# A change to a kernel

A Trainium2 kernel in raw Bass. Each change is traced through the code before it is run; then its result is given, and at the end why.

## The inputs

From the reference program:

~~~python
kernel_name = 'mk_metaformer_d1_conv_nchw128_348d61'
_drawn_inputs = setup_inputs
def setup_inputs(seed: int = 0):
    np.random.seed(seed)
    _w = jnp.asarray
    def _rec_inputs():
        import jax
        import jax.numpy as jnp
        _gk = jax.random.key(seed)
        x = -0.000125 + 0.9999 * jax.random.normal(jax.random.fold_in(_gk, 1), (16, 128, 128, 128), jnp.float32)
        return x
    x = _rec_inputs()
    def _L0_conv_setup():
        import jax, jax.numpy as jnp
        import numpy as np
        HEADS = 4
        DIM_HEAD = 32
        DIM = 128
        HIDDEN = HEADS * DIM_HEAD
        key = jax.random.key(seed)
        k1, k2, k3, k4 = jax.random.split(key, 4)
        b, c, h, w = (16, DIM, 128, 128)
        x = jax.random.normal(k1, (b, c, h, w), dtype=jnp.float32)
        w_qkv = jax.random.normal(k2, (HIDDEN * 3, DIM), dtype=jnp.float32) * (1.0 / np.sqrt(DIM))
        w_out = jax.random.normal(k3, (DIM, HIDDEN), dtype=jnp.float32) * (1.0 / np.sqrt(HIDDEN))
        b_out = jax.random.normal(k4, (DIM,), dtype=jnp.float32) * 0.01
        g = jnp.ones((DIM,), dtype=jnp.float32)
        return {'x': x, 'w_qkv': w_qkv, 'w_out': w_out, 'b_out': b_out, 'g': g}
    _L0_conv_all = _L0_conv_setup()
    _L0_conv_in = {k: v for k, v in _L0_conv_all.items() if k in ('w_qkv', 'w_out', 'b_out', 'g', )}
    del _L0_conv_all
    def _L0_ffn_setup():
        import jax, jax.numpy as jnp
        import numpy as np
        BN_EPS = 1e-05
        key = jax.random.key(seed)
        k1, k2, k3 = jax.random.split(key, 3)
        B, T, I, H = (64, 2048, 128, 128)
        x = jax.random.normal(k1, (B, T, I), dtype=jnp.float32)
        W = jax.random.normal(k2, (H, I), dtype=jnp.float32) * (1.0 / np.sqrt(I))
        V = jnp.linalg.qr(jax.random.normal(k3, (H, H), dtype=jnp.float32))[0]
        gamma = jnp.ones((H,), dtype=jnp.float32)
        beta = jnp.zeros((H,), dtype=jnp.float32)
        return {'x': x, 'W': W, 'V': V, 'gamma': gamma, 'beta': beta}
    _L0_ffn_all = _L0_ffn_setup()
    _L0_ffn_in = {k: v for k, v in _L0_ffn_all.items() if k in ('W', 'V', 'gamma', 'beta', )}
    del _L0_ffn_all
    return {
        "x": x,
        "L0_conv_w_qkv": _L0_conv_in["w_qkv"],
        "L0_conv_w_out": _L0_conv_in["w_out"],
        "L0_conv_b_out": _L0_conv_in["b_out"],
        "L0_conv_g": _L0_conv_in["g"],
        "L0_ffn_W": _L0_ffn_in["W"],
        "L0_ffn_V": _L0_ffn_in["V"],
        "L0_ffn_gamma": _L0_ffn_in["gamma"],
        "L0_ffn_beta": _L0_ffn_in["beta"],
    }
def setup_inputs(seed=0):
    import zlib
    import numpy as np
    out = dict(_drawn_inputs(seed))
    spreads = {'L0_conv_g': (1.0, 0.2), 'L0_ffn_gamma': (1.0, 0.6), 'L0_ffn_beta': (0.0, 0.556)}
    factors = {'L0_conv_w_qkv': 8.0, 'L0_conv_w_out': 8.0}
    for name, (base, spread) in spreads.items():
        noise = np.random.default_rng([zlib.crc32(name.encode()), seed]).standard_normal(out[name].shape)
        drawn = base * np.exp(spread * noise) if base else spread * noise
        out[name] = jnp.asarray(drawn.astype(out[name].dtype))
    for name, factor in factors.items():
        out[name] = (out[name] * factor).astype(out[name].dtype)
    return out
~~~

## The kernel

This version passes the check below. Parts that the changes do not touch are left out, as marked.

~~~python
import numpy as np
import concourse.bass as bass
from concourse import mybir
from contextlib import ExitStack
F32 = mybir.dt.float32
BF16 = mybir.dt.bfloat16
I32 = mybir.dt.int32
ALU = mybir.AluOpType
ACT = mybir.ActivationFunctionType
AX = mybir.AxisListType.X
C = 128
HEADS = 4
DH = C // HEADS
CH = 512
TL = CH // 128
SEG = 1024
SG = 4
ST = CH // SG
T = 64
GS = 4
NG = T // GS
WARM = NG // 2
RING = 2
CONTRACT = 1.01
HEAD = 8
FIRST = 16
D = 7
def build(nc, x, w_qkv, w_out, b_out, g, W, V, gamma, beta, out):
    B, _, N = x.shape
    NC = N // CH
    J = N // SEG
    NB = SEG // T
    COLS = B * J
    CC = COLS // 2
    XP = 1
    IPM = SEG // ST
    TOK = B * N
    assert J % SG == 0 and IPM % 4 == 0 and ST % T == 0 and SG % XP == 0 and NB % 2 == 0 and CC * GS <= 512
    assert 3 * NG <= C and WARM % 2 == 0
    assert NC > FIRST + 8 and NC % 8 == 0 and B >= 4 and B % 2 == 0
    x1_s = nc.dram_tensor("x1_scratch", (NB, C, COLS, T), F32).ap()
    r_s = nc.dram_tensor("r_scratch", (3, NB, XP, T, COLS // XP), BF16).ap()
    x_v = x.rearrange("b c (m s n) -> b c m s n", s=SG, n=SEG)
    with ExitStack() as ctx:
        def sem(name):
            return ctx.enter_context(nc.semaphore(name))
        def sb(name, shape, dt=F32, stack=ctx):
            return stack.enter_context(nc.sbuf_tensor(name, shape, dt))
        bank = [ctx.enter_context(nc.psum_tensor(f"bank{i}", [C, 512], F32)) for i in range(8)]
        ident = sb("ident", [C, C])
        VT = sb("VT", [C, C])
        WzT = sb("WzT", [C, C])
        zbias = sb("zbias", [C, 1])
        r_all = sb("r_all", [C, TOK // C])
        pick = sb("pick", [C, NG, C], BF16)
        r_t = [sb(f"r_t{p}", [C, XP, GS, COLS // XP], BF16) for p in range(2)]
        y = [sb(f"y{c}", [C, RING, GS, CC]) for c in range(2)]
        y_start = [sb(f"y_start{c}", [C, CC]) for c in range(2)]
        n_sweeps = sb("n_sweeps", [1, 1], I32)
        w_in, ident_ok = sem("w_in"), sem("ident_ok")
        wT_ps, cert = sem("wT_ps"), sem("cert")
        wT_sb, setup, setup_pool, dve_chain = (sem(s) for s in ("wT_sb", "setup", "setup_pool", "dve_chain"))
# ... lines 63 to 72 left out
        q_in = [sem(f"q_in{i}") for i in range(4)]
        o_ps, o_sq, o_sum, o_var, o_rstd, o_nrm, on_ps, x1_sb, x1T_ps, s_bn, s_mv, s_var, s_rstd, gram_ps, s_kept, thT_sb = (
            sem(s) for s in ("o_ps", "o_sq", "o_sum", "o_var", "o_rstd", "o_nrm", "on_ps", "x1_sb", "x1T_ps", "s_bn", "s_mv", "s_var",
                             "s_rstd", "gram_ps", "s_kept", "thT_sb"))
        W_mid, qkv_mid = sem("W_mid"), sem("qkv_mid")
        x1_st = [sem(f"x1_st{i}") for i in range(4)]
        r_perm, r_split, r_st, r_zero, pick_ok = (sem(s) for s in ("r_perm", "r_split", "r_st", "r_zero", "pick_ok"))
        bn_c, bn_ps, bn_var, bn_veps, bn_rstd, bn_w, bn_wps, bn_done = (
            sem(s) for s in ("bn_c", "bn_ps", "bn_var", "bn_veps", "bn_rstd", "bn_w", "bn_wps", "bn_done"))
        settled = {e.engine: sem(f"settled_{n}") for n, e in (("sp", nc.sync), ("pool", nc.gpsimd), ("dve", nc.vector))}
        r_in = [sem(f"r_in{p}") for p in range(2)]
        x1_in = [sem(f"x1_in{p}") for p in range(2)]
        out_st = [sem(f"out_st{p}") for p in range(2)]
        start_ok = [sem(f"start_ok{c}") for c in range(2)]
        r_ps = [sem(f"r_ps{c}") for c in range(2)]
        th_ok = [sem(f"th_ok{c}") for c in range(2)]
        z_done = [sem(f"z_done{c}") for c in range(2)]
        pre_ps = [sem(f"pre_ps{c}") for c in range(2)]
        y_sb = [sem(f"y_sb{c}") for c in range(2)]
        slot_free = [sem(f"slot_free{c}") for c in range(2)]
        a = ExitStack()
        def sa(name, shape, dt=F32):
            return sb(name, shape, dt, a)
        wqkv_in = sa("wqkv_in", [C, 3, C])
# ... lines 97 to 104 left out
        WT = sa("WT", [C, C])
        head_mask = sa("head_mask", [C, C])
        tmp = sa("tmp", [C, C])
        small = sa("small", [C, 16])
        cert_row = sa("cert_row", [1, 4])
        minus_half = sa("minus_half", [C, TL])
        veps = sa("veps", [C, 3, TL])
        zeros = sa("zeros", [C, 2 * (C + 1)])
        rP = sa("rP", [C, IPM, COLS])
        rS = sa("rS", [C, 3, IPM, COLS], BF16)
        cov = sa("cov", [C, C + 1])
        Wz = sa("Wz", [C, C])
        xin = sa("xin", [C, 4, CH])
        bn6 = sa("bn6", [C, TL, 6])
        mv = sa("mv", [C, 2, TL, 2])
        rstd = sa("rstd", [C, 2, TL])
# ... lines 121 to 128 left out
        GT = sa("GT", [C, C])
        ctxT = sa("ctxT", [C, C])
        MT = sa("MT", [C, C])
# ... lines 132 to 154 left out
        def settle(eng):
            eng.sem_inc(settled[eng.engine], 1)
        class Step:
            def __init__(self, b, s, k=None, last=B):
                self.b, self.s, self.k, self.last = b, s, k, last
            def has(self, lag):
                if not isinstance(self.b, int):
                    assert 2 * NC + self.s >= lag
                    return True
                n, end = self.b * NC + self.s - lag, (B if lag < NC else self.last) * NC
                if self.k is not None:
                    assert (0 <= n) == (0 <= n + NC - 1 - self.s) and (n < end) == (n + NC - 1 - self.s < end)
                return 0 <= n < end
            def upto(self, lag):
                return self.b * NC + (0 if self.k is None else self.k * 4) + self.s - lag + 1
            def slot(self, lag, ring):
                return (self.s - lag) % ring
            def in_slot(self, lag, ring):
                return self.b * (NC // ring) + (0 if self.k is None else self.k * (4 // ring)) + (self.s - lag) // ring + 1
            def in_image(self, lag):
                return (self.s - lag) % NC if self.k is None else self.k * 4 + (self.s - lag)
            def at(self, s):
                return self.k is None and self.s == s and (not isinstance(self.b, int) or 1 <= self.b <= B)
        A2 = NC + D
        TAIL = D + 5
        class Tail(Step):
            def __init__(self, s, k=None):
                super().__init__(B - 1, s, k)
            def has(self, lag):
                if self.k is not None:
                    assert lag <= self.s < self.s + NC - HEAD
                return 0 <= self.s - lag < NC
        def images(eng, step, tail):
            def image(b, first):
                for s in range(first):
                    step(Step(b, s, None, B - 1))
                with eng.Fori(0, (NC - first) // 4) as k:
                    for s in range(first, first + 4):
                        step(Step(b, s, k, B - 1))
            image(0, FIRST)
            image(1, FIRST)
            with eng.Fori(2, B - 1) as b:
                image(b, HEAD)
            image(B - 1, FIRST)
            for s in range(D):
                step(Step(B, s, None, B - 1))
            for s in range(HEAD):
                if s < 5:
                    step(Step(B, D + s, None, B - 1))
                tail(Tail(s))
            with eng.Fori(0, (NC - HEAD) // 4) as k:
                for s in range(HEAD, HEAD + 4):
                    tail(Tail(s, k))
            for s in range(NC, NC + 6):
                tail(Tail(s))
        def store_r(eng, half):
            dst = r_s.rearrange("e (i k) x t q -> e k t i (x q)", k=ST // T)
            for e in range(3):
                eng.wait_ge(r_split, e + 1)
                for k in range(half, ST // T, 2):
                    eng.dma_start(dst[e, k], rS[k * T:(k + 1) * T, e]).then_inc(r_st, 16)
        a.close()
        x1_t = [sb("x1_t0", [C, COLS, T])]
        if COLS * T < 10240:
            sb("gap", [C, 10240 - COLS * T])
        x1_t.append(sb("x1_t1", [C, COLS, T]))
        th_t = [sb(f"th_t{c}", [C, 2, GS, CC]) for c in range(2)]
        z_b = [[bank[1], bank[2]], [bank[3], bank[4]]]
        r_b = [bank[5], bank[6]]
        out_v = out.rearrange("b c (j k t) -> k c b j t", k=NB, t=T)
        SWEEP = NB * NG
        y0 = [yb[:].rearrange("p (x b j) -> p x b j", x=XP, j=J // XP) for yb in y_start]
        def load_x1(sp, blk, p):
            sp.dma_start(x1_t[p][:], x1_s[bass.ds(blk, 1)].rearrange("o c s t -> (o c) s t")).then_inc(x1_in[p], 16)
        def scan_dma(sp):
            def load_r(blk, p):
                src = r_s[:, bass.ds(blk, 1)].rearrange("e o x (g u) q -> e g (o x) (u q)", u=GS)
                for e in range(3):
                    sp.dma_start(r_t[p][e * NG:(e + 1) * NG].rearrange("g x u q -> g x (u q)"), src[e]).then_inc(r_in[p], 16)
            sp.wait_ge(bn_done, 1)
            sp.wait_ge(r_zero, 2)
            load_r(NB - 1, 1)
            sweeps = sp.value_load(n_sweeps[0:1, 0:1], min_val=1, max_val=J)
            with sp.Fori(0, sweeps) as w:
                def loads(blk, p, used, stored):
                    if used is not None:
                        for c in range(2):
                            sp.wait_ge(th_ok[c], used)
                            settle(sp)
                    load_r(blk, p)
                    if stored is not None:
                        sp.wait_ge(out_st[p], stored)
                        settle(sp)
                    load_x1(sp, blk, p)
                def store(blk, p):
                    for c in range(2):
                        sp.wait_ge(slot_free[c], w * SWEEP + blk * NG + NG + RING)
                        settle(sp)
                    src = x1_t[p][:].rearrange("c (b j) t -> c b j t", j=J)
                    for b in range(B):
                        sp.dma_start(out_v[bass.ds(blk, 1), :, b].rearrange("o c j t -> (o c) j t"), src[:, b]).then_inc(out_st[p], 16)
                stores = w * (NB // 2)
                loads(0, 0, None, None)
                loads(1, 1, w * SWEEP + WARM, None)
                with sp.Fori(0, (NB - 2) // 2) as k:
                    for p in range(2):
                        store(2 * k + p, p)
                        loads(2 * k + 2 + p, p, w * SWEEP + WARM + (2 * k + p + 1) * NG, (stores + k + 1) * 16 * B)
                for p in range(2):
                    store(NB - 2 + p, p)
                for p in range(2):
                    sp.wait_ge(out_st[p], (stores + NB // 2) * 16 * B)
                    settle(sp)
        def scan_tensor(pe):
            def block_steps(group, p, loaded, start, ahead, skip=0):
                n = NG - skip
                def r_piece(g, c):
                    q, h = (p, g + skip) if g < n else (1 - p, g - n)
                    if g in (0, n) and c == 0:
                        pe.wait_ge(r_in[q], 48 * (loaded if q == p else loaded + 1 - p))
                    if not isinstance(group, int) or group + g > 0:
                        pe.wait_ge(th_ok[c], group + g)
                    pe.matmul(r_b[c][:, 0:GS * CC], pick[:, h], r_t[q][:, :, :, c * (CC // XP):(c + 1) * (CC // XP)]
                              .rearrange("e x u q -> e u x q"), start=True, stop=True).then_inc(r_ps[c], 1)
                def z_piece(g, u, c):
                    if u == 0:
                        pe.wait_ge(th_ok[c], group + g + 1)
                    i = pe.matmul(z_b[c][g % 2][:, u * CC:(u + 1) * CC], WzT[:], th_t[c][:, g % 2, u, :],
                                  start=(u == 0), stop=False, skip_group_check=True)
                    if u == GS - 1:
                        i.then_inc(z_done[c], 1)
                if start is not None:
                    for g in range(2):
                        for c in range(2):
                            r_piece(g, c)
                        if g == 0:
                            for u in range(GS):
                                for c in range(2):
                                    z_piece(0, u, c)
                for g in range(n):
                    for u in range(GS):
                        for c in range(2):
                            if g == 0 and u == 0 and start is not None:
                                pe.wait_ge(start_ok[c], start)
                                last = y_start[c][:]
                            else:
                                pe.wait_ge(y_sb[c], (group + g) * GS + u)
                                last = y[c][:, (g if u else g - 1) % RING, (u - 1) % GS, :]
                            pe.matmul(z_b[c][g % 2][:, u * CC:(u + 1) * CC], VT[:], last, start=False, stop=(u == GS - 1),
                                      skip_group_check=True).then_inc(pre_ps[c], 1)
                            if g + 1 < n:
                                z_piece(g + 1, u, c)
                            if u == 1 and (g + 2 < n or ahead and g + 2 == n):
                                r_piece(g + 2, c)
                if ahead:
                    for u in range(GS):
                        for c in range(2):
                            z_piece(n, u, c)
                    for c in range(2):
                        r_piece(n + 1, c)
            block_steps(0, 1, 1, 1, False, NG - WARM)
            sweeps = pe.value_load(n_sweeps[0:1, 0:1], min_val=1, max_val=J)
            with pe.Fori(0, sweeps) as w:
                half = w * (NB // 2)
                first = w * SWEEP + WARM
                block_steps(first, 0, half + 1, w + 2, True)
                with pe.Fori(0, NB // 2 - 1) as k:
                    for i in range(2):
                        block_steps(first + (2 * k + 1 + i) * NG, 1 - i, half + k + 2, None, True)
                block_steps(first + (NB - 1) * NG, 1, half + NB // 2 + 1, None, False)
        def scan_scalar(act):
            def block_steps(group, used, n=NG):
                for g in range(n):
                    for u in range(GS):
                        for c in range(2):
                            act.wait_ge(pre_ps[c], (group + g) * GS + u + 1)
                            if u == 0 and used is not None:
                                act.wait_ge(slot_free[c], used + g + 1)
                            act.activation(y[c][:, g % RING, u, :], z_b[c][g % 2][:, u * CC:(u + 1) * CC], ACT.Sigmoid,
                                           bias=zbias[:]).then_inc(y_sb[c], 1)
            act.wait_ge(bn_done, 1)
            block_steps(0, None, WARM)
            sweeps = act.value_load(n_sweeps[0:1, 0:1], min_val=1, max_val=J)
            with act.Fori(0, sweeps) as w:
                with act.Fori(0, NB) as k:
                    block_steps(w * SWEEP + k * NG + WARM, w * SWEEP + k * NG)
        def scan_vector(dve):
            def block_steps(group, p, loaded, first, ahead, skip=0):
                n = NG - skip
                def scale(g, c):
                    q, h = (p, g + skip) if g < n else (1 - p, g - n)
                    if g in (0, n) and c == 0:
                        dve.wait_ge(x1_in[q], 16 * (loaded if q == p else loaded + 1 - p))
                    dve.wait_ge(r_ps[c], group + g + 1)
                    if not isinstance(group, int) or group + g > 1:
                        dve.wait_ge(z_done[c], group + g - 1)
                    dve.tensor_tensor(th_t[c][:, g % 2].rearrange("p u (x q) -> p u x q", x=XP),
                                      x1_t[q][:, c * CC:(c + 1) * CC, h * GS:(h + 1) * GS].rearrange("p (q x) u -> p u x q", x=XP),
                                      r_b[c][:, 0:GS * CC].rearrange("p (u x q) -> p u x q", u=GS, x=XP),
                                      ALU.mult).then_inc(th_ok[c], 1)
                if first:
                    for g in range(2):
                        for c in range(2):
                            scale(g, c)
                for g in range(n):
                    if g + 2 < n or ahead and g == n - 1:
                        for c in range(2):
                            scale(min(g + 2, n), c)
                if ahead:
                    for c in range(2):
                        scale(n + 1, c)
            for c in range(2):
                dve.memset(y_start[c][:], 0.0).then_inc(start_ok[c], 1)
                dve.sem_inc(slot_free[c], RING)
            block_steps(0, 1, 1, True, False, NG - WARM)
            sweeps = dve.value_load(n_sweeps[0:1, 0:1], min_val=1, max_val=J)
            with dve.Fori(0, sweeps) as w:
                half = w * (NB // 2)
                start = w * SWEEP + WARM
                for c in range(2):
                    dve.wait_ge(y_sb[c], start * GS)
                    ends = y[c][:, RING - 1, GS - 1, :].rearrange("p (x b j) -> p x b j", x=XP, j=J // XP)
                    for x in range(1, XP):
                        dve.tensor_copy(y0[c][:, x], ends[:, x - 1])
                    dve.tensor_copy(y0[c][:, 0, :, 1:J // XP], ends[:, XP - 1, :, 0:J // XP - 1]).then_inc(start_ok[c], 1)
                block_steps(start, 0, half + 1, True, True)
                with dve.Fori(0, NB // 2 - 1) as k:
                    for i in range(2):
                        block_steps(start + (2 * k + 1 + i) * NG, 1 - i, half + k + 2, False, True)
                block_steps(start + (NB - 1) * NG, 1, half + NB // 2 + 1, False, False)
        def scan_pool(pool):
            def block_adds(group, p):
                for g in range(NG):
                    for c in range(2):
# ... lines 389 to 400 left out
        def _(sp):
# ... lines 402 to 425 left out
            def image(b, steps):
                for s in range(steps):
                    S = Step(b, s)
# ... lines 429 to 450 left out
            image(B, NC)
            image(B + 1, TAIL)
            for u in range(4):
                sp.wait_ge(x1_st[u], B * (NC // 4) * 16 * (ST // T))
            sp.wait_ge(gram_ps, B * NC)
            load_x1(sp, NB - 1, 1)
            store_r(sp, 0)
            sp.wait_ge(r_st, 3 * (ST // T) * 16)
            scan_dma(sp)
        @block.tensor
        def _(pe):
            pe.wait_ge(w_in, 8 * 16)
            pe.wait_ge(ident_ok, 1)
            pe.wait_ge(qkv_mid, 1)
            srcs = [wqkv_in[:, 0, :], wqkv_in[:, 1, :], wqkv_in[:, 2, :], wout_in[:]]
            for i, s in enumerate(srcs):
                pe.transpose(bank[1][:, i * C:(i + 1) * C], s, ident[:]).then_inc(wT_ps, 1)
            pe.wait_ge(W_mid, 1)
            for i, s in enumerate([W_in[:], V_in[:]]):
                pe.transpose(bank[2][:, i * C:(i + 1) * C], s, ident[:]).then_inc(wT_ps, 1)
            pe.wait_ge(wT_sb, 6)
            pe.matmul(bank[3][:, 0:C], VT[:], VT[:], start=True, stop=True).then_inc(wT_ps, 1)
            pe.wait_ge(cert, 1)
            pe.transpose(bank[3][0:1, C:2 * C], small[:, 0:1], ident[:]).then_inc(wT_ps, 1)
            pe.matmul(bank[0][:, 0:2 * (C + 1)], zeros[:, 0:C], zeros[:], start=True, stop=False, skip_group_check=True)
            pe.wait_ge(setup, 1)
# ... lines 477 to 575 left out
            def tail(S):
                if S.has(0):
                    pe.wait_ge(q_in[S.slot(0, 4)], 16 * S.in_slot(0, 4))
                    if S.k is None and S.s < 2:
                        pe.wait_ge(m_sb, B)
                        pe.wait_ge(o_nrm, (B - 1) * NC)
                        pe.wait_ge(ek_sb, B * NC)
                    else:
                        pe.wait_ge(o_nrm, S.upto(2))
                    for t in range(TL):
                        i = pe.matmul(o_t[S.slot(0, 2)][:, tile(t)], qin[:, S.slot(0, 4), tile(t)], MT[:], start=True, stop=True)
                    i.then_inc(o_ps, 1)
                if S.has(2):
                    pe.wait_ge(o_nrm, S.upto(2))
                    pe.wait_ge(x1_sb, S.upto(3))
                    if S.k is None and S.s == 2:
                        pe.wait_ge(qh_sb, B * NC)
                    for t in range(TL):
                        i = pe.transpose(oq_b[:, tile(t)], onT[:, S.slot(2, 2), tile(t)], ident[:])
                    i.then_inc(on_ps, 1)
                if S.has(3):
                    pe.wait_ge(x1_sb, S.upto(3))
                    if S.k is None and S.s < 5:
                        pe.wait_ge(thT_sb, (B - 1) * NC)
                    else:
                        pe.wait_ge(thT_sb, S.upto(5))
                    for t in range(TL):
                        i = pe.transpose(x1T_t[S.slot(3, 2)][:, tile(t)], x1o[:, S.slot(3, 4), tile(t)], ident[:])
                    i.then_inc(x1T_ps, 1)
                if S.has(5):
                    pe.wait_ge(thT_sb, S.upto(5))
                    for t in range(TL):
                        i = pe.matmul(gram, thT[:, S.slot(5, 2), t, 0:C], thT[:, S.slot(5, 2), t, :], start=False, stop=False,
                                      skip_group_check=True)
                    i.then_inc(gram_ps, 1)
            images(pe, step, tail)
            pe.wait_ge(bn_c, 1)
            pe.matmul(bank[1][:, 0:C + 1], WT[:], cov[:], start=True, stop=True).then_inc(bn_ps, 1)
            pe.wait_ge(bn_w, 1)
            pe.transpose(bank[2][:, 0:C], Wz[:], ident[:]).then_inc(bn_wps, 1)
            pe.wait_ge(bn_done, 1)
            pe.wait_ge(pick_ok, 4)
            scan_tensor(pe)
        @block.scalar
        def _(act):
            act.wait_ge(wT_ps, 6)
            for i, d in enumerate([WqT[:], WkT[:], WvT[:], WoT[:]]):
                act.copy(d, bank[1][:, i * C:(i + 1) * C]).then_inc(wT_sb, 1)
            for i, d in enumerate([WT[:], VT[:]]):
                act.copy(d, bank[2][:, i * C:(i + 1) * C]).then_inc(wT_sb, 1)
            def step(S):
                if S.has(2):
                    act.wait_ge(xh_ps, S.upto(2))
                    if S.has(4):
                        act.wait_ge(q_ps, S.upto(4))
                    act.copy(xh[:, S.slot(2, 2), :], kx_b[:]).then_inc(xh_sb, 1)
                if S.at(4):
                    act.wait_ge(gT_ps, S.b)
                    act.copy(GT[:], q_b[:, 0:C]).then_inc(gT_sb, 1)
                if S.has(A2):
                    act.wait_ge(o_ps, S.upto(A2))
# ... lines 637 to 680 left out
                if S.has(2):
                    if S.has(6):
                        act.wait_ge(g_res, S.upto(6))
                    a4, p = S.slot(2, 4), S.slot(2, 2)
                    act.activation(alpha[:, a4:a4 + 1], nmax[:, 1 - p:2 - p], ACT.Exp, bias=nmax[:, p:p + 1], scale=-1.0).then_inc(al_sb, 1)
            def tail(S):
                if S.has(5):
                    p = S.slot(5, 2)
                    act.wait_ge(s_rstd, S.upto(5))
                    act.wait_ge(gram_ps, S.upto(7))
                    for t in range(TL):
                        i = act.activation(thT[:, p, t, 0:C], x1T_t[p][:, t * C:(t + 1) * C], ACT.Copy, scale=srstd[:, p, t:t + 1])
                    i.then_inc(thT_sb, 1)
                if S.has(0):
                    p = S.slot(0, 2)
                    act.wait_ge(o_ps, S.upto(0))
                    act.wait_ge(o_sum, S.upto(2))
                    act.activation(sq[:, p, :], o_t[p][:], ACT.Square).then_inc(o_sq, 1)
                if S.has(1):
                    p = S.slot(1, 2)
                    act.wait_ge(o_rstd, S.upto(1))
                    act.wait_ge(on_ps, S.upto(3))
                    for t in range(TL):
                        i = act.activation(onT[:, p, t * C:(t + 1) * C], o_t[p][:, t * C:(t + 1) * C], ACT.Copy,
                                           scale=orstd[:, p, t:t + 1])
                    i.then_inc(o_nrm, 1)
            images(act, step, tail)
            store_r(act, 1)
            scan_scalar(act)
        @block.gpsimd
        def _(pool):
            pool.memset(minus_half[:], -0.5)
            pool.memset(ident[:], 0.0).then_inc(setup_pool, 1)
            pool.wait_ge(setup_pool, 1)
            pool.affine_select(out=ident[:], in_=ident[:], compare_op=ALU.not_equal, fill=1.0, base=0,
                               pattern=[[-1, C]], channel_multiplier=1).then_inc(ident_ok, 1)
            pool.memset(pick[:], 0.0).then_inc(pick_ok, 1)
            for e in range(3):
                pool.wait_ge(pick_ok, e + 1)
                pool.affine_select(out=pick[:], in_=pick[:], compare_op=ALU.not_equal, fill=1.0, base=-NG * e,
                                   pattern=[[-1, NG], [0, C]], channel_multiplier=1).then_inc(pick_ok, 1)
            def step(S):
                if S.has(A2 + 3):
                    p = S.slot(A2 + 3, 2)
                    pool.wait_ge(s_mv, S.upto(A2 + 3))
                    if S.has(A2 + 4):
                        pool.wait_ge(s_rstd, S.upto(A2 + 4))
                    settle(pool)
                    pool.tensor_scalar(veps[:, 2, :], smv[:, p, :, 1], 1e-5, None, ALU.add).then_inc(s_var, 1)
                    if S.has(A2 + 5):
                        pool.wait_ge(thT_sb, S.upto(A2 + 5))
                        pool.wait_ge(s_kept, S.upto(A2 + 5))
                    pool.wait_ge(s_var, S.upto(A2 + 3))
                    pool.tensor_tensor(srstd[:, p, :], veps[:, 2, :], minus_half[:], ALU.pow).then_inc(s_rstd, 1)
                if S.has(4):
# ... lines 736 to 738 left out
                    pool.tensor_tensor(qhT[:, S.slot(4, 2), :].rearrange("q (h d) -> q h d", d=DH),
                                       qs[:, S.slot(4, 4), :].rearrange("q (h d) -> q h d", d=DH),
                                       q_inv[:, S.slot(4, 2), :].unsqueeze(2).to_broadcast([C, TL * HEADS, DH]),
                                       ALU.mult).then_inc(q_nrm, 1)
                if S.has(A2):
                    p = S.slot(A2, 2)
# ... lines 745 to 775 left out
            def tail(S):
                if S.has(4):
                    p = S.slot(4, 2)
                    pool.wait_ge(s_mv, S.upto(4))
                    pool.wait_ge(s_rstd, S.upto(5))
                    settle(pool)
                    pool.tensor_scalar(veps[:, 2, :], smv[:, p, :, 1], 1e-5, None, ALU.add).then_inc(s_var, 1)
                    pool.wait_ge(thT_sb, S.upto(6))
                    pool.wait_ge(s_kept, S.upto(6))
                    pool.wait_ge(s_var, S.upto(4))
                    pool.tensor_tensor(srstd[:, p, :], veps[:, 2, :], minus_half[:], ALU.pow).then_inc(s_rstd, 1)
                if S.has(0):
                    p = S.slot(0, 2)
                    pool.wait_ge(o_sum, S.upto(0))
                    pool.wait_ge(o_rstd, S.upto(1))
                    settle(pool)
                    pool.tensor_scalar(veps[:, 1, :], ssq[:, p, :], 1.0 / C, 1e-5, ALU.mult, ALU.add).then_inc(o_var, 1)
                    pool.wait_ge(o_nrm, S.upto(2))
                    pool.wait_ge(o_var, S.upto(0))
                    pool.tensor_tensor(orstd[:, p, :], veps[:, 1, :], minus_half[:], ALU.pow).then_inc(o_rstd, 1)
                if S.has(4):
                    pool.wait_ge(s_rstd, S.upto(4))
                    pool.tensor_copy(r_all[:, bass.ds((S.upto(4) - 1) * TL, TL)], srstd[:, S.slot(4, 2), :]).then_inc(s_kept, 1)
            images(pool, step, tail)
            pool.wait_ge(bn_var, 1)
# ... lines 801 to 806 left out
        def _(dve):
            step_n = [0]
            def chain(ins):
                step_n[0] += 1
                ins.then_inc(dve_chain, 1)
                dve.wait_ge(dve_chain, step_n[0])
            chain(dve.memset(head_mask[:], 0.0))
            for h in range(HEADS):
                dve.memset(head_mask[h * DH:(h + 1) * DH, h * DH:(h + 1) * DH], 1.0)
            dve.memset(zeros[:], 0.0)
            for p in range(2):
                dve.memset(r_t[p][:], 0.0).then_inc(r_zero, 1)
            chain(dve.memset(thT[:, :, :, C:C + 1], 1.0))
            for i in range(4):
                chain(dve.memset(xhT[:, i, :, C:C + 1], 1.0))
            dve.wait_ge(w_in, 8 * 16)
            chain(dve.tensor_reduce(w_mean[:], wqkv_in[:], AX, ALU.add))
            chain(dve.tensor_scalar(w_mean[:], w_mean[:], 1.0 / C, None, ALU.mult))
            dve.tensor_tensor(wqkv_in[:], wqkv_in[:], w_mean[:].unsqueeze(2).to_broadcast([C, 3, C]), ALU.subtract).then_inc(qkv_mid, 1)
            chain(dve.tensor_reduce(small[:, 3:4], b_rows[:], AX, ALU.add))
            chain(dve.tensor_scalar(small[:, 4:5], small[:, 3:4], 1.0 / C, None, ALU.mult))
            chain(dve.tensor_scalar(bias_rows[:], b_rows[:], small[:, 4:5], 1.0 / HEADS, ALU.subtract, ALU.mult))
            chain(dve.tensor_reduce(small[:, 14:15], W_in[:], AX, ALU.add))
            chain(dve.tensor_scalar(small[:, 15:16], small[:, 14:15], 1.0 / C, None, ALU.mult))
            dve.tensor_scalar(W_in[:], W_in[:], small[:, 15:16], None, ALU.subtract).then_inc(W_mid, 1)
            dve.wait_ge(W_mid, 1)
            dve.wait_ge(wT_sb, 6)
# ... lines 834 to 836 left out
            dve.wait_ge(wT_ps, 7)
            dve.tensor_reduce(small[:, 0:1], bank[3][:, 0:C], AX, ALU.add, apply_absolute_value=True).then_inc(cert, 1)
            dve.wait_ge(wT_ps, 8)
            chain(dve.tensor_reduce(cert_row[:, 0:1], bank[3][0:1, C:2 * C], AX, ALU.max))
# ... lines 841 to 947 left out
            def tail(S):
                if S.has(2):
                    u = S.slot(2, 4)
                    dve.wait_ge(on_ps, S.upto(2))
                    dve.wait_ge(x2_in[u], 16 * S.in_slot(2, 4))
                    dve.wait_ge(x1T_ps, S.upto(6))
                    dve.wait_ge(x1_st[u], 16 * (ST // T) * S.in_slot(6, 4))
                    dve.scalar_tensor_tensor(x1o[:, u, :], oq_b[:], cols_in[:, 2:3], x2in[:, u, :], ALU.mult, ALU.add).then_inc(x1_sb, 1)
                if S.has(0):
                    p = S.slot(0, 2)
                    dve.wait_ge(o_sq, S.upto(0))
                    dve.wait_ge(o_var, S.upto(2))
                    dve.tensor_reduce(ssq[:, p, :], sq[:, p, :].rearrange("n (t c) -> n t c", c=C), AX, ALU.add).then_inc(o_sum, 1)
                if S.has(3):
                    p = S.slot(3, 2)
                    dve.wait_ge(x1T_ps, S.upto(3))
                    dve.wait_ge(s_mv, S.upto(4))
                    for t in range(TL):
                        i = dve.bn_stats(s6[:, t, :], x1T_t[p][:, t * C:(t + 1) * C])
                    i.then_inc(s_bn, 1)
                    dve.wait_ge(s_var, S.upto(5))
                    dve.wait_ge(s_bn, S.upto(3))
                    settle(dve)
                    for t in range(TL):
                        i = dve.bn_aggr(smv[:, p, t, :], s6[:, t, :])
                    i.then_inc(s_mv, 1)
            images(dve, step, tail)
            dve.wait_ge(s_kept, B * NC)
            r_from = r_all[:].rearrange("p (q i s) -> p i q s", i=IPM, s=SG)
            r_to = rP[:].rearrange("p i (q s) -> p i q s", s=SG)
            for i in range(IPM):
                dve.tensor_copy(r_to[:, i], r_from[:, i]).then_inc(r_perm, 1)
            dve.wait_ge(r_perm, IPM)
            for e in range(3):
                dve.tensor_copy(rS[:, e], rP[:]).then_inc(r_split, 1)
                dve.wait_ge(r_split, e + 1)
                if e < 2:
                    chain(dve.tensor_tensor(rP[:], rP[:], rS[:, e], ALU.subtract))
            dve.wait_ge(gram_ps, B * NC)
            dve.tensor_scalar(cov[:], gram, 1.0 / TOK, None, ALU.mult).then_inc(bn_c, 1)
            dve.wait_ge(bn_ps, 1)
            chain(dve.tensor_tensor(tmp[:], bank[1][:, 0:C], W_in[:], ALU.mult))
            chain(dve.tensor_reduce(small[:, 6:7], tmp[:], AX, ALU.add))
            chain(dve.tensor_copy(small[:, 7:8], bank[1][:, C:C + 1]))
            chain(dve.tensor_tensor(small[:, 8:9], small[:, 7:8], small[:, 7:8], ALU.mult))
            dve.tensor_tensor(small[:, 9:10], small[:, 6:7], small[:, 8:9], ALU.subtract).then_inc(bn_var, 1)
            dve.wait_ge(bn_rstd, 1)
            chain(dve.tensor_tensor(small[:, 11:12], small[:, 10:11], cols_in[:, 0:1], ALU.mult))
            dve.tensor_scalar(Wz[:], W_in[:], small[:, 11:12], None, ALU.mult).then_inc(bn_w, 1)
            chain(dve.tensor_tensor(small[:, 12:13], small[:, 7:8], small[:, 11:12], ALU.mult))
            chain(dve.tensor_tensor(zbias[:], cols_in[:, 1:2], small[:, 12:13], ALU.subtract))
            dve.wait_ge(bn_wps, 1)
            dve.tensor_copy(WzT[:], bank[2][:, 0:C]).then_inc(bn_done, 1)
            scan_vector(dve)
_INS = ["x", "L0_conv_w_qkv", "L0_conv_w_out", "L0_conv_g", "L0_conv_b_out", "L0_ffn_W", "L0_ffn_V", "L0_ffn_gamma", "L0_ffn_beta"]
def program(nc, shapes):
    t = {n: nc.dram_tensor(f"in_{n}", s, F32, kind="ExternalInput").ap() for n, s in shapes.items()}
    out = nc.dram_tensor("out", shapes["x"], F32, kind="ExternalOutput").ap()
    build(nc, t["x"].rearrange("b c h w -> b c (h w)"), t["L0_conv_w_qkv"], t["L0_conv_w_out"], t["L0_conv_b_out"],
          t["L0_conv_g"], t["L0_ffn_W"], t["L0_ffn_V"], t["L0_ffn_gamma"], t["L0_ffn_beta"],
          out.rearrange("b c h w -> b c (h w)"))
# ... lines 1009 to 1017 left out
~~~

## The check

Each version is built for the chip and then run in the instruction-level simulator with its race detector on. The run must end, and the outputs must be finite and agree with the reference within bounds. A version can fail by a data race, a semaphore race, a deadlock, NaN or inf, wrong values, a read of memory that it has not written, or a refusal by the build. The simulator fills memory that was never written with NaN and refuses most reads of bytes that still belong to an earlier tile.

## Change 1, to the kernel above

~~~diff
--- before.py
+++ after.py
@@ -3,7 +3,6 @@
 from concourse import mybir
 from contextlib import ExitStack
 F32 = mybir.dt.float32
-BF16 = mybir.dt.bfloat16
 I32 = mybir.dt.int32
 ALU = mybir.AluOpType
 ACT = mybir.ActivationFunctionType
@@ -22,6 +21,7 @@
 WARM = NG // 2
 RING = 2
 CONTRACT = 1.01
+Q = 32
 HEAD = 8
 FIRST = 16
 D = 7
@@ -36,10 +36,10 @@
     IPM = SEG // ST
     TOK = B * N
     assert J % SG == 0 and IPM % 4 == 0 and ST % T == 0 and SG % XP == 0 and NB % 2 == 0 and CC * GS <= 512
-    assert 3 * NG <= C and WARM % 2 == 0
+    assert WARM % 2 == 0 and CC % Q == 0 and CC == C and C == 4 * Q and XP == 1
     assert NC > FIRST + 8 and NC % 8 == 0 and B >= 4 and B % 2 == 0
     x1_s = nc.dram_tensor("x1_scratch", (NB, C, COLS, T), F32).ap()
-    r_s = nc.dram_tensor("r_scratch", (3, NB, XP, T, COLS // XP), BF16).ap()
+    r_s = nc.dram_tensor("r_scratch", (NB, Q, COLS // Q, T), F32).ap()
     x_v = x.rearrange("b c (m s n) -> b c m s n", s=SG, n=SEG)
     with ExitStack() as ctx:
         def sem(name):
@@ -52,8 +52,7 @@
         WzT = sb("WzT", [C, C])
         zbias = sb("zbias", [C, 1])
         r_all = sb("r_all", [C, TOK // C])
-        pick = sb("pick", [C, NG, C], BF16)
-        r_t = [sb(f"r_t{p}", [C, XP, GS, COLS // XP], BF16) for p in range(2)]
+        r_t = [sb(f"r_t{p}", [C, COLS // Q, T]) for p in range(2)]
         y = [sb(f"y{c}", [C, RING, GS, CC]) for c in range(2)]
         y_start = [sb(f"y_start{c}", [C, CC]) for c in range(2)]
         n_sweeps = sb("n_sweeps", [1, 1], I32)
@@ -76,7 +75,7 @@
                              "s_rstd", "gram_ps", "s_kept", "thT_sb"))
         W_mid, qkv_mid = sem("W_mid"), sem("qkv_mid")
         x1_st = [sem(f"x1_st{i}") for i in range(4)]
-        r_perm, r_split, r_st, r_zero, pick_ok = (sem(s) for s in ("r_perm", "r_split", "r_st", "r_zero", "pick_ok"))
+        rT_ps, rT_sb, r_st = (sem(s) for s in ("rT_ps", "rT_sb", "r_st"))
         bn_c, bn_ps, bn_var, bn_veps, bn_rstd, bn_w, bn_wps, bn_done = (
             sem(s) for s in ("bn_c", "bn_ps", "bn_var", "bn_veps", "bn_rstd", "bn_w", "bn_wps", "bn_done"))
         settled = {e.engine: sem(f"settled_{n}") for n, e in (("sp", nc.sync), ("pool", nc.gpsimd), ("dve", nc.vector))}
@@ -84,7 +83,7 @@
         x1_in = [sem(f"x1_in{p}") for p in range(2)]
         out_st = [sem(f"out_st{p}") for p in range(2)]
         start_ok = [sem(f"start_ok{c}") for c in range(2)]
-        r_ps = [sem(f"r_ps{c}") for c in range(2)]
+        r_wide = [sem(f"r_wide{c}") for c in range(2)]
         th_ok = [sem(f"th_ok{c}") for c in range(2)]
         z_done = [sem(f"z_done{c}") for c in range(2)]
         pre_ps = [sem(f"pre_ps{c}") for c in range(2)]
@@ -110,8 +109,7 @@
         minus_half = sa("minus_half", [C, TL])
         veps = sa("veps", [C, 3, TL])
         zeros = sa("zeros", [C, 2 * (C + 1)])
-        rP = sa("rP", [C, IPM, COLS])
-        rS = sa("rS", [C, 3, IPM, COLS], BF16)
+        rT = sa("rT", [C, 2, SEG])
         cov = sa("cov", [C, C + 1])
         Wz = sa("Wz", [C, C])
         xin = sa("xin", [C, 4, CH])
@@ -207,12 +205,11 @@
                     tail(Tail(s, k))
             for s in range(NC, NC + 6):
                 tail(Tail(s))
+        r_banks = [[bank[3], bank[4]], [bank[6], bank[7]]]
         def store_r(eng, half):
-            dst = r_s.rearrange("e (i k) x t q -> e k t i (x q)", k=ST // T)
-            for e in range(3):
-                eng.wait_ge(r_split, e + 1)
-                for k in range(half, ST // T, 2):
-                    eng.dma_start(dst[e, k], rS[k * T:(k + 1) * T, e]).then_inc(r_st, 16)
+            for i in range(C // Q):
+                dst = r_s[:, :, half * (CC // Q) + i, :].rearrange("k q t -> q k t")
+                eng.dma_start(dst, rT[i * Q:(i + 1) * Q, half].rearrange("q (k t) -> q k t", t=T)).then_inc(r_st, 16)
         a.close()
         x1_t = [sb("x1_t0", [C, COLS, T])]
         if COLS * T < 10240:
@@ -220,7 +217,7 @@
         x1_t.append(sb("x1_t1", [C, COLS, T]))
         th_t = [sb(f"th_t{c}", [C, 2, GS, CC]) for c in range(2)]
         z_b = [[bank[1], bank[2]], [bank[3], bank[4]]]
-        r_b = [bank[5], bank[6]]
+        r_b = [[bank[5], bank[0]], [bank[6], bank[7]]]
         out_v = out.rearrange("b c (j k t) -> k c b j t", k=NB, t=T)
         SWEEP = NB * NG
         y0 = [yb[:].rearrange("p (x b j) -> p x b j", x=XP, j=J // XP) for yb in y_start]
@@ -228,11 +225,9 @@
             sp.dma_start(x1_t[p][:], x1_s[bass.ds(blk, 1)].rearrange("o c s t -> (o c) s t")).then_inc(x1_in[p], 16)
         def scan_dma(sp):
             def load_r(blk, p):
-                src = r_s[:, bass.ds(blk, 1)].rearrange("e o x (g u) q -> e g (o x) (u q)", u=GS)
-                for e in range(3):
-                    sp.dma_start(r_t[p][e * NG:(e + 1) * NG].rearrange("g x u q -> g x (u q)"), src[e]).then_inc(r_in[p], 16)
+                for i in range(C // Q):
+                    sp.dma_start(r_t[p][i * Q:(i + 1) * Q], r_s[bass.ds(blk, 1)].rearrange("o q i t -> (o q) i t")).then_inc(r_in[p], 16)
             sp.wait_ge(bn_done, 1)
-            sp.wait_ge(r_zero, 2)
             load_r(NB - 1, 1)
             sweeps = sp.value_load(n_sweeps[0:1, 0:1], min_val=1, max_val=J)
             with sp.Fori(0, sweeps) as w:
@@ -266,16 +261,7 @@
                     sp.wait_ge(out_st[p], (stores + NB // 2) * 16 * B)
                     settle(sp)
         def scan_tensor(pe):
-            def block_steps(group, p, loaded, start, ahead, skip=0):
-                n = NG - skip
-                def r_piece(g, c):
-                    q, h = (p, g + skip) if g < n else (1 - p, g - n)
-                    if g in (0, n) and c == 0:
-                        pe.wait_ge(r_in[q], 48 * (loaded if q == p else loaded + 1 - p))
-                    if not isinstance(group, int) or group + g > 0:
-                        pe.wait_ge(th_ok[c], group + g)
-                    pe.matmul(r_b[c][:, 0:GS * CC], pick[:, h], r_t[q][:, :, :, c * (CC // XP):(c + 1) * (CC // XP)]
-                              .rearrange("e x u q -> e u x q"), start=True, stop=True).then_inc(r_ps[c], 1)
+            def block_steps(group, start, ahead, n=NG):
                 def z_piece(g, u, c):
                     if u == 0:
                         pe.wait_ge(th_ok[c], group + g + 1)
@@ -284,13 +270,9 @@
                     if u == GS - 1:
                         i.then_inc(z_done[c], 1)
                 if start is not None:
-                    for g in range(2):
+                    for u in range(GS):
                         for c in range(2):
-                            r_piece(g, c)
-                        if g == 0:
-                            for u in range(GS):
-                                for c in range(2):
-                                    z_piece(0, u, c)
+                            z_piece(0, u, c)
                 for g in range(n):
                     for u in range(GS):
                         for c in range(2):
@@ -304,24 +286,18 @@
                                       skip_group_check=True).then_inc(pre_ps[c], 1)
                             if g + 1 < n:
                                 z_piece(g + 1, u, c)
-                            if u == 1 and (g + 2 < n or ahead and g + 2 == n):
-                                r_piece(g + 2, c)
                 if ahead:
                     for u in range(GS):
                         for c in range(2):
                             z_piece(n, u, c)
-                    for c in range(2):
-                        r_piece(n + 1, c)
-            block_steps(0, 1, 1, 1, False, NG - WARM)
+            block_steps(0, 1, False, WARM)
             sweeps = pe.value_load(n_sweeps[0:1, 0:1], min_val=1, max_val=J)
             with pe.Fori(0, sweeps) as w:
-                half = w * (NB // 2)
                 first = w * SWEEP + WARM
-                block_steps(first, 0, half + 1, w + 2, True)
-                with pe.Fori(0, NB // 2 - 1) as k:
-                    for i in range(2):
-                        block_steps(first + (2 * k + 1 + i) * NG, 1 - i, half + k + 2, None, True)
-                block_steps(first + (NB - 1) * NG, 1, half + NB // 2 + 1, None, False)
+                block_steps(first, w + 2, True)
+                with pe.Fori(1, NB - 1) as k:
+                    block_steps(first + k * NG, None, True)
+                block_steps(first + (NB - 1) * NG, None, False)
         def scan_scalar(act):
             def block_steps(group, used, n=NG):
                 for g in range(n):
@@ -341,28 +317,41 @@
         def scan_vector(dve):
             def block_steps(group, p, loaded, first, ahead, skip=0):
                 n = NG - skip
+                def widen(g, c):
+                    q, h = (p, g + skip) if g < n else (1 - p, g - n)
+                    if g in (0, n) and c == 0:
+                        dve.wait_ge(r_in[q], 16 * (C // Q) * (loaded if q == p else loaded + 1 - p))
+                    if not isinstance(group, int) or group + g > 1:
+                        dve.wait_ge(th_ok[c], group + g - 1)
+                    dve.transpose(r_b[c][g % 2][:], r_t[q][:, c * (CC // Q):(c + 1) * (CC // Q), h * GS:(h + 1) * GS]
+                                  .rearrange("p i u -> p u i").unsqueeze(3).to_broadcast([C, GS, CC // Q, Q])).then_inc(r_wide[c], 1)
                 def scale(g, c):
                     q, h = (p, g + skip) if g < n else (1 - p, g - n)
                     if g in (0, n) and c == 0:
                         dve.wait_ge(x1_in[q], 16 * (loaded if q == p else loaded + 1 - p))
-                    dve.wait_ge(r_ps[c], group + g + 1)
                     if not isinstance(group, int) or group + g > 1:
                         dve.wait_ge(z_done[c], group + g - 1)
-                    dve.tensor_tensor(th_t[c][:, g % 2].rearrange("p u (x q) -> p u x q", x=XP),
-                                      x1_t[q][:, c * CC:(c + 1) * CC, h * GS:(h + 1) * GS].rearrange("p (q x) u -> p u x q", x=XP),
-                                      r_b[c][:, 0:GS * CC].rearrange("p (u x q) -> p u x q", u=GS, x=XP),
-                                      ALU.mult).then_inc(th_ok[c], 1)
+                    dve.wait_ge(r_wide[c], group + g + 1)
+                    dve.tensor_tensor(th_t[c][:, g % 2], x1_t[q][:, c * CC:(c + 1) * CC, h * GS:(h + 1) * GS].rearrange("p q u -> p u q"),
+                                      r_b[c][g % 2][:].rearrange("p (u q) -> p u q", u=GS), ALU.mult).then_inc(th_ok[c], 1)
+                def turn(g, c):
+                    if c == 0:
+                        widen(g, 1)
+                    elif g + 1 < n or ahead and g + 1 < n + 2:
+                        widen(g + 1, 0)
+                    scale(g, c)
                 if first:
+                    widen(0, 0)
                     for g in range(2):
                         for c in range(2):
-                            scale(g, c)
-                for g in range(n):
-                    if g + 2 < n or ahead and g == n - 1:
+                            turn(g, c)
+                for g in range(2, n):
+                    for c in range(2):
+                        turn(g, c)
+                if ahead:
+                    for g in range(n, n + 2):
                         for c in range(2):
-                            scale(min(g + 2, n), c)
-                if ahead:
-                    for c in range(2):
-                        scale(n + 1, c)
+                            turn(g, c)
             for c in range(2):
                 dve.memset(y_start[c][:], 0.0).then_inc(start_ok[c], 1)
                 dve.sem_inc(slot_free[c], RING)
@@ -454,8 +443,7 @@
                 sp.wait_ge(x1_st[u], B * (NC // 4) * 16 * (ST // T))
             sp.wait_ge(gram_ps, B * NC)
             load_x1(sp, NB - 1, 1)
-            store_r(sp, 0)
-            sp.wait_ge(r_st, 3 * (ST // T) * 16)
+            sp.wait_ge(r_st, COLS // Q * 16)
             scan_dma(sp)
         @block.tensor
         def _(pe):
@@ -609,12 +597,19 @@
                                       skip_group_check=True)
                     i.then_inc(gram_ps, 1)
             images(pe, step, tail)
+            pe.wait_ge(s_kept, B * NC)
+            r_of = r_all[:].rearrange("p (q i s) -> p i q s", i=IPM, s=SG)
+            for half in range(2):
+                for i in range(IPM):
+                    t = pe.transpose(r_banks[half][i // 4][:, i % 4 * C:(i % 4 + 1) * C], r_of[:, i, half * (CC // SG):(half + 1) * (CC // SG)],
+                                     ident[:])
+                    if i % 4 == 3:
+                        t.then_inc(rT_ps, 1)
             pe.wait_ge(bn_c, 1)
             pe.matmul(bank[1][:, 0:C + 1], WT[:], cov[:], start=True, stop=True).then_inc(bn_ps, 1)
             pe.wait_ge(bn_w, 1)
             pe.transpose(bank[2][:, 0:C], Wz[:], ident[:]).then_inc(bn_wps, 1)
             pe.wait_ge(bn_done, 1)
-            pe.wait_ge(pick_ok, 4)
             scan_tensor(pe)
         @block.scalar
         def _(act):
@@ -705,7 +700,12 @@
                                            scale=orstd[:, p, t:t + 1])
                     i.then_inc(o_nrm, 1)
             images(act, step, tail)
-            store_r(act, 1)
+            for half in range(2):
+                for i in range(2):
+                    act.wait_ge(rT_ps, 2 * half + i + 1)
+                    act.copy(rT[:, half, i * 512:(i + 1) * 512], r_banks[half][i][:]).then_inc(rT_sb, 1)
+                act.wait_ge(rT_sb, 2 * half + 2)
+                store_r(act, half)
             scan_scalar(act)
         @block.gpsimd
         def _(pool):
@@ -714,11 +714,6 @@
             pool.wait_ge(setup_pool, 1)
             pool.affine_select(out=ident[:], in_=ident[:], compare_op=ALU.not_equal, fill=1.0, base=0,
                                pattern=[[-1, C]], channel_multiplier=1).then_inc(ident_ok, 1)
-            pool.memset(pick[:], 0.0).then_inc(pick_ok, 1)
-            for e in range(3):
-                pool.wait_ge(pick_ok, e + 1)
-                pool.affine_select(out=pick[:], in_=pick[:], compare_op=ALU.not_equal, fill=1.0, base=-NG * e,
-                                   pattern=[[-1, NG], [0, C]], channel_multiplier=1).then_inc(pick_ok, 1)
             def step(S):
                 if S.has(A2 + 3):
                     p = S.slot(A2 + 3, 2)
@@ -814,8 +809,6 @@
             for h in range(HEADS):
                 dve.memset(head_mask[h * DH:(h + 1) * DH, h * DH:(h + 1) * DH], 1.0)
             dve.memset(zeros[:], 0.0)
-            for p in range(2):
-                dve.memset(r_t[p][:], 0.0).then_inc(r_zero, 1)
             chain(dve.memset(thT[:, :, :, C:C + 1], 1.0))
             for i in range(4):
                 chain(dve.memset(xhT[:, i, :, C:C + 1], 1.0))
@@ -972,17 +965,6 @@
                         i = dve.bn_aggr(smv[:, p, t, :], s6[:, t, :])
                     i.then_inc(s_mv, 1)
             images(dve, step, tail)
-            dve.wait_ge(s_kept, B * NC)
-            r_from = r_all[:].rearrange("p (q i s) -> p i q s", i=IPM, s=SG)
-            r_to = rP[:].rearrange("p i (q s) -> p i q s", s=SG)
-            for i in range(IPM):
-                dve.tensor_copy(r_to[:, i], r_from[:, i]).then_inc(r_perm, 1)
-            dve.wait_ge(r_perm, IPM)
-            for e in range(3):
-                dve.tensor_copy(rS[:, e], rP[:]).then_inc(r_split, 1)
-                dve.wait_ge(r_split, e + 1)
-                if e < 2:
-                    chain(dve.tensor_tensor(rP[:], rP[:], rS[:, e], ALU.subtract))
             dve.wait_ge(gram_ps, B * NC)
             dve.tensor_scalar(cov[:], gram, 1.0 / TOK, None, ALU.mult).then_inc(bn_c, 1)
             dve.wait_ge(bn_ps, 1)
~~~

### Trace

1. Hunks in order.
- Constants and asserts: `BF16` goes and `Q = 32` comes; `3 * NG <= C` is replaced.
- `r_s` becomes fp32 (16, 32, 8, 64). `pick` goes. `r_t[p]` becomes fp32 [128, 8, 64].
- Semaphores: `r_perm, r_split, r_zero, pick_ok` go, `rT_ps, rT_sb` come, `r_ps` becomes `r_wide`.
- `rP`/`rS` become `rT` [128, 2, 1024].
- `r_banks` is banks 3, 4, 6, 7. `store_r` is rewritten. `r_b` becomes [[5, 0], [6, 7]].
- `load_r` issues four DMAs.
- PE scan: `r_piece` and the block parameters go.
- DVE scan: `widen`, `scale` and `turn` in a new order.
- SP: waits for `r_st`, `COLS // Q * 16`. PE: transposes of `r_all`. ACT: copies and both stores. Pool and DVE: `pick`, `r_t` memsets and the split removed.

2. Sizes. B=16, N=16384, J=16, NB=16, COLS=256, CC=128, IPM=8, ST=128, NG=16, WARM=8. The new assert holds: 128 % 32 = 0, CC = C = 128 = 4·32, XP = 1. `r_t` takes 8·64·4 = 2048 bytes, as the old 4·256·2 did. `rT` takes 8192 bytes against 8192 + 12288, and `pick` frees 4096. Space shrinks.

3. Is the layout of r right? `r_of[:, i, half*32:(half+1)*32]` is 32·4 = 128 columns of `r_all`, so the transpose gives partition = column within the half and free = i·128+p, the token in the segment. `store_r` sends partitions 32i to 32i+31 to `r_s[k, q, half*4+i, t]`, where k·64+t is the token. The old block index was 2i+k over partition halves, the same token. `load_r` repeats the 32 q rows in each of the four partition quadrants. Content agrees.

4. Does the DVE transpose spread r properly? Input dims are u (4), i (4) and a broadcast of 32, 512 columns in all. The Trainium skill's VectorE page says this transpose works in 32×32 blocks. Each block holds r(q) constant along its columns; transposed, every partition holds r(q) at column q. The output at u·128+i·32+q matches `scale`'s `(u q)` view. The output is fp32, exactly one 2 KiB bank, so the 4-byte PSUM write rule holds. For a PSUM destination of this transpose, the skill's table names SBUF as the usual target and states no prohibition; some build risk remains. The input has three free dims after the partition dim.

5. Who still uses banks 3, 4, 6, 7 when PE overwrites them? The alias lines are left out, but in the tail PE's last gram matmul waited for `thT_sb` of the last chunk (ACT's last read of `x1T_t`), and earlier PE waits covered `o_nrm` and `x1_sb`. `x1T_ps` tiles were also read by `bn_stats`, which precedes `s_mv`, `s_rstd` and `thT_sb`. `r_all` is complete by `pe.wait_ge(s_kept, B * NC)`. That closes the tail readers.

6. Store counts. `rT_ps` rises at i=3 and i=7 per half: 1, 2, 3, 4, matching `2 * half + i + 1`. `rT_sb` reaches 2 then 4 before each `store_r`. Eight DMAs give `r_st` 128, and SP waits 8·16 = 128. Banks 3 and 4 are reused as z banks only after `th_ok`, which needs `r_in`, which needs `r_st`, which needs ACT's copies. Banks 6 and 7 close along the same chain. Bank 0 presumably holds gram; `cov` is read before `bn_done`, and the scan follows.

7. Memory reuse. `x1_t[0]` is loaded after `bn_done` and `r_st`, so `rT` is dead. DVE lost its `s_kept` wait, yet PE has it before `bn_ps`, which leads to `bn_done`. `x1_t[1]` starts 64 KiB up; `rT` follows only small visible arrays plus unseen lines 97-104, and the later arrays moved down. No new overlap is visible.

8. `r_in` counts. Each load adds 64 and the wait is `16 * (C // Q) * loaded` = 64·loaded. First: `r_in[1]` ≥ 64 for the warm block; block 0 in sweep 0 needs `r_in[0]` ≥ 64; block 1 needs `r_in[1]` ≥ 128. SP reloads only after `th_ok` covers the block, and each `scale` follows its `widen`. These agree.

9. Do the widens cover every group? Warm block: n=8, first, not ahead. `widen(0, 0)`; turn(0,0) gives widen(0,1), scale(0,0); turn(0,1) gives widen(1,0), scale(0,1); turn(1,1) gives widen(2,0). Middle: turn(5,1) gives widen(6,0). Last: turn(7,1) has 8 < 8 false and `ahead` False, so none. `r_wide[0]` = `r_wide[1]` = 8.

10. Block 0: group = 8, n=16, first, ahead. Again `widen(0, 0)`, then turns 0 to 15. turn(15,1): `ahead and 16 < 18`, widen(16,0). The ahead loop runs g=16 and 17: turn(16,0) widen(16,1); turn(16,1) has 17 < 18, widen(17,0); turn(17,0) widen(17,1); turn(17,1) has 18 < 18 false, so no widen. Half 0 was widened for g = 0..17, 18 times. `r_wide[0]` = 8+18 = 26, and `r_wide[1]` = 26.

11. Block 1: group = 24, `first` False, so neither `widen(0, 0)` nor turns 0 and 1 run. The first call is turn(2,0): `widen(2, 1)` takes `r_wide[1]` to 27. Then `scale(2, 0)` waits `dve.wait_ge(r_wide[c], group + g + 1)` = `r_wide[0]` ≥ 27. Does anything raise it from 26? The only increment is `widen` with c=0, called in the `first` branch or from `turn(g, 1)`. The next such call, turn(2,1), sits behind the waiting `scale` in DVE's own stream, and it would be widen(3,0). Group 2 of half 0 is widened by nobody: the previous block stopped at n+1 and this one starts at turn(2,0).

12. Do other engines rescue it? PE, ACT and SP never touch `r_wide`. PE's `z_piece(2, 0, 0)` needs `th_ok[0]` ≥ 27, which comes only from the blocked scale. ACT then runs out of `pre_ps` and SP of `slot_free`. Everything stops. `widen`'s own wait, `th_ok` ≥ group+g-1 = 25, is satisfied already, so the fault is just the missing call.

13. PE's new loop `Fori(1, NB - 1)` covers blocks 1 to 14 with groups first+k·16, and block 15 follows; parity is even throughout. PE itself agrees with the old numbering.

14. Weighing. The stall at the second block of the first sweep is certain on every schedule. Ahead of it stand only a possible refusal of a transpose operand form and unseen alias lines. The forecast is that the run reaches block 1 and hangs in DVE's wait for `r_wide[0]` ≥ 27.

Verdict before the run: it deadlocks (chance of passing: 3 in 100).

### Result

The version was refused by the build.

~~~text
AssertionError: matmul: the stationary operand (lhsT) lowers to [[2048, 128], [32, 32], [1, 4]], which must be a [K, M] pattern with exactly one free dimension (got 3 dims including the partition dim); slice or rearrange lhsT so its free dims merge (the compiler back end: "RHS AP can only have one free dimension")
  line 996, in kernel: program(nc, {n: arrays[n].shape for n in _INS})
  line 988, in program: build(nc, t["x"].rearrange("b c h w -> b c (h w)"), t["L0_conv_w_qkv"], t["L0_conv_w_out"], t["L0_conv_b_out"],
  line 448, in build: @block.tensor
  line 604, in _: t = pe.transpose(r_banks[half][i // 4][:, i % 4 * C:(i % 4 + 1) * C], r_of[:, i, half * (CC // SG):(half + 1) * (CC // SG)],
~~~

## Trying a fix

The build refuses the `pe.transpose` of `r_of`, whose data operand is the stationary one. `[2048, 128]` is the partition dim of `r_all`, 262144 / 128 columns wide. `[32, 32]` is `q`, stepping `IPM * SG` = 32, and `[1, 4]` is `s`. Step 32 is not 4 times step 1, so they cannot merge. The change removed `rP`, which held `(q s)` contiguously, and took the strided view straight to PE. A repair has to supply 128 evenly stepped columns in the same order; restoring the permuting copies does so and leaves `rT` and `store_r` as they are. Step 11 found a second fault behind this: `turn(n + 1, 1)` never widens group `n + 2` for half 0. Dropping the bound after `ahead` supplies that call.

~~~diff
--- before.py
+++ after.py
@@ -76,5 +76,5 @@
         W_mid, qkv_mid = sem("W_mid"), sem("qkv_mid")
         x1_st = [sem(f"x1_st{i}") for i in range(4)]
-        rT_ps, rT_sb, r_st = (sem(s) for s in ("rT_ps", "rT_sb", "r_st"))
+        r_perm, rT_ps, rT_sb, r_st = (sem(s) for s in ("r_perm", "rT_ps", "rT_sb", "r_st"))
         bn_c, bn_ps, bn_var, bn_veps, bn_rstd, bn_w, bn_wps, bn_done = (
             sem(s) for s in ("bn_c", "bn_ps", "bn_var", "bn_veps", "bn_rstd", "bn_w", "bn_wps", "bn_done"))
@@ -110,4 +110,5 @@
         veps = sa("veps", [C, 3, TL])
         zeros = sa("zeros", [C, 2 * (C + 1)])
+        rP = sa("rP", [C, IPM, COLS])
         rT = sa("rT", [C, 2, SEG])
         cov = sa("cov", [C, C + 1])
@@ -338,5 +339,5 @@
                     if c == 0:
                         widen(g, 1)
-                    elif g + 1 < n or ahead and g + 1 < n + 2:
+                    elif g + 1 < n or ahead:
                         widen(g + 1, 0)
                     scale(g, c)
@@ -598,9 +599,8 @@
                     i.then_inc(gram_ps, 1)
             images(pe, step, tail)
-            pe.wait_ge(s_kept, B * NC)
-            r_of = r_all[:].rearrange("p (q i s) -> p i q s", i=IPM, s=SG)
+            pe.wait_ge(r_perm, IPM)
             for half in range(2):
                 for i in range(IPM):
-                    t = pe.transpose(r_banks[half][i // 4][:, i % 4 * C:(i % 4 + 1) * C], r_of[:, i, half * (CC // SG):(half + 1) * (CC // SG)],
+                    t = pe.transpose(r_banks[half][i // 4][:, i % 4 * C:(i % 4 + 1) * C], rP[:, i, half * CC:(half + 1) * CC],
                                      ident[:])
                     if i % 4 == 3:
@@ -966,4 +966,9 @@
                     i.then_inc(s_mv, 1)
             images(dve, step, tail)
+            dve.wait_ge(s_kept, B * NC)
+            r_from = r_all[:].rearrange("p (q i s) -> p i q s", i=IPM, s=SG)
+            r_to = rP[:].rearrange("p i (q s) -> p i q s", s=SG)
+            for i in range(IPM):
+                dve.tensor_copy(r_to[:, i], r_from[:, i]).then_inc(r_perm, 1)
             dve.wait_ge(gram_ps, B * NC)
             dve.tensor_scalar(cov[:], gram, 1.0 / TOK, None, ALU.mult).then_inc(bn_c, 1)
~~~

Each stationary operand becomes 128 adjacent columns, and `r_perm` reaches 8 before PE reads them. `rP` and `rT` take 16384 bytes per partition, below the former 20480. In the scan each ahead block leaves half 0 widened one group further, so both halves' `r_wide` counts meet their waits, and bank parity stays even. The chief risk is the DVE transpose of a broadcast view into PSUM, which the first refusal kept from being built; its operand shapes differ. Chance of passing: 60 in 100.

The patched version passed the check.

The run confirms that the build takes the one-run operand and the DVE transpose of a broadcast view into PSUM, and that the scan ends with right values; the patched version was not run on a chip. The patch cures both faults. No run tested the `elif` hunk alone. It gives up the direct read of `r_all`: eight DVE copies and `rP` return, and PE waits for all eight, though its first transpose needs only one.

## Why change 1 failed

The rule that decides the case comes from the message: a stationary operand must have exactly one free dimension. The Trainium skill's TensorE page gives a transpose as `in.T @ identity`, which makes the data that operand. Before the change DVE's `tensor_copy` took the strided view, and no printed PE instruction read `r_all`.

The second fault has its own rule: where a schedule issues work ahead across a block boundary, each block must issue exactly those pieces of the next block's work that the next block does not issue itself. `turn(2, 0)` widens only half 1, so the block before has to widen group 2 for half 0.

On a chip. The build refuses this version, so no program exists and nothing reaches a chip.

The trace in hindsight. Step 3 settled only which token lands where. It counted the slice as "32·4 = 128 columns of `r_all`" and took that number as enough for a transpose, without writing out the steps of `"p (q i s) -> p i q s"`. Step 4 examined operand form only for the DVE transpose, which the patched version keeps and which the build accepts. Step 14 allowed for a refused transpose operand without naming the PE slice.

Steps 10 to 12 recount correctly: the hang in DVE is a real second fault by the printed code. The verdict of a deadlock failed only because the build stopped first. The patched version repairs both, so no run shows that hang by itself.

To carry over. When a change feeds a strided view straight to `pe.transpose` or to a matmul's stationary side, write out its [step, count] pairs and check that the free dims merge into one before tracing counts or semaphores.
